# A change to a kernel

A Trainium2 kernel in raw Bass. Each change is traced through the code before it is run; then its result is given, and at the end why.

## The inputs

From the reference program:

~~~python
kernel_name = 'mk_metaformer_d2_conv_nchw1024_r4_d5f992'
~~~

The reference program's inputs, by name, type and shape:

~~~text
x: float32 [4, 256, 24, 24]
L0_conv_global_token: float32 [1, 1, 64]
L0_conv_in_proj_w: float32 [256, 64]
L0_conv_conv_w: float32 [128, 4]
L0_conv_conv_b: float32 [128]
L0_conv_x_proj_w: float32 [36, 128]
L0_conv_dt_proj_w: float32 [128, 4]
L0_conv_dt_proj_b: float32 [128]
L0_conv_A_log: float32 [128, 16]
L0_conv_D: float32 [128]
L0_conv_out_proj_w: float32 [64, 128]
L0_ffn_gate_w: float32 [8, 256]
L0_ffn_w1: float32 [8, 1024, 256]
L0_ffn_w2: float32 [8, 256, 1024]
L1_conv_global_token: float32 [1, 1, 64]
L1_conv_in_proj_w: float32 [256, 64]
L1_conv_conv_w: float32 [128, 4]
L1_conv_conv_b: float32 [128]
L1_conv_x_proj_w: float32 [36, 128]
L1_conv_dt_proj_w: float32 [128, 4]
L1_conv_dt_proj_b: float32 [128]
L1_conv_A_log: float32 [128, 16]
L1_conv_D: float32 [128]
L1_conv_out_proj_w: float32 [64, 128]
L1_ffn_gate_w: float32 [8, 256]
L1_ffn_w13_weight: float32 [8, 1024, 256]
L1_ffn_w2_weight: float32 [8, 256, 512]
~~~

## The kernel

This version passes the check below. Parts that the changes do not touch are left out, as marked.

~~~python
from contextlib import ExitStack, contextmanager
import concourse.bass as bass
from concourse import mybir
F32 = mybir.dt.float32
BF16 = mybir.dt.bfloat16
U32 = mybir.dt.uint32
ALU = mybir.AluOpType
ACT = mybir.ActivationFunctionType
AX = mybir.AxisListType.X
P = 128
BATCH, SIDE = 4, 24
PIX = SIDE * SIDE
TOK = BATCH * PIX
ROWS = 4
PT = ROWS * SIDE
T = 4 * PT
NT = TOK // PT
TPB = PIX // PT
N = 16
TAPS = 4
E = 8
# ... lines 22 to 27 left out
CN = 4
# ... lines 29 to 31 left out
BC = 96
# ... lines 33 to 38 left out
PACKW = _at
@contextmanager
def semaphores(nc):
    made = []
    def new(name):
        made.append(nc.alloc_semaphore(name))
        return made[-1]
    yield new
    nc.clear_and_free_semaphores(made)
    nc.all_engine_barrier()
def wait(eng, sem, count):
    if isinstance(count, int) and count <= 0:
        return
    eng.wait_ge(sem, count)
# ... lines 53 to 57 left out
def layer_norm(nc, m, L, eps, tok=None, loads=()):
    X, ps, ones = m["X"], m["ps"], m["ones_c"]
    seq = tok is not None
    NB = 2 * BATCH if seq else 6
    W = TOK // NB
# ... lines 63 to 68 left out
    def rows(v):
# ... lines 70 to 72 left out
    with ExitStack() as ctx:
        new = ctx.enter_context(semaphores(nc))
        sem = {k: new(f"{L}_{k}") for k in ("mean", "cent", "sq", "var", "ln", "rstd", "norm")}
        sq = ctx.enter_context(nc.sbuf_tensor(f"{L}_sq", [P, 2, 2, W], F32))
        rs = ctx.enter_context(nc.sbuf_tensor(f"{L}_rs", [P, 2, 2, W], F32))
        block = ctx.enter_context(nc.Block())
        @block.sync
        def _(sp):
            for dst, src, s in loads:
                sp.dma_start(dst, src).then_inc(s, 16)
        @block.tensor
        def _(pe):
            for q in range(NB + 1):
                if q < NB:
                    wait(pe, sem["cent"], q - 1)
                    for i in range(2):
                        mm = nc.tensor.matmul(ps[:, q % 2, 0:W], ones[:], X[:, i, q * W:(q + 1) * W],
                                              start=(i == 0), stop=(i == 1))
                    mm.then_inc(sem["mean"], 1)
                if q > 0:
                    b = q - 1
                    pe.wait_ge(sem["sq"], 2 * b + 2)
                    wait(pe, sem["ln"], b - 1)
                    for i in range(2):
                        mm = nc.tensor.matmul(ps[:, 2 + b % 2, 0:W], ones[:], sq[:, b % 2, i, :],
                                              start=(i == 0), stop=(i == 1))
                    mm.then_inc(sem["var"], 1)
        @block.vector
        def _(dve):
            if seq:
                dve.wait_ge(loads[0][2], 16)
                for b in range(BATCH):
                    nc.vector.memset(m["Xn"][:, b * IMG:b * IMG + 1], 0.0)
                    nc.vector.tensor_copy(m["Xn"][:, b * IMG + 1:b * IMG + PAD], tok)
            for q in range(NB + 1):
                if q < NB:
                    dve.wait_ge(sem["mean"], q + 1)
                    nc.vector.tensor_tensor(block_of(q), X[:, :, q * W:(q + 1) * W].rearrange(
                        "p i (h w) -> p i h w", w=IN), both(ps[:, q % 2, 0:W]), ALU.subtract
                        ).then_inc(sem["cent"], 1)
                if q > 0:
                    b = q - 1
                    dve.wait_ge(sem["rstd"], b + 1)
                    nc.vector.tensor_tensor(block_of(b), block_of(b), both(rs[:, b % 2, 0, :]), ALU.mult
                                            ).then_inc(sem["norm"], 1)
        @block.scalar
        def _(act):
            nc.scalar.preload_act_table_set(EXP_LN)
            for q in range(NB + 1):
                if q < NB:
                    act.wait_ge(sem["cent"], q + 1)
                    wait(act, sem["var"], q - 1)
                    for i in range(2):
                        nc.scalar.activation(rows(sq[:, q % 2, i, :]), block_of(q)[:, i], ACT.Square
                                             ).then_inc(sem["sq"], 1)
                if q > 0:
                    b = q - 1
                    act.wait_ge(sem["var"], b + 1)
                    wait(act, sem["norm"], b - 1)
                    nc.scalar.activation(rs[:, b % 2, 1, :], ps[:, 2 + b % 2, 0:W], ACT.Ln, bias=eps
                                         ).then_inc(sem["ln"], 1)
                    act.wait_ge(sem["ln"], b + 1)
                    nc.scalar.activation(rs[:, b % 2, 0, :], rs[:, b % 2, 1, :], ACT.Exp, scale=-0.5
                                         ).then_inc(sem["rstd"], 1)
def softplus_steps(nc, act, pool, sem, s, ps, bias, u, dt, w, k):
    def absolute():
        nc.scalar.activation(s["a"], ps, ACT.Abs, bias=bias).then_inc(sem["abs"], 1)
    def relu():
        nc.scalar.activation(s["r"], ps, ACT.Relu, bias=bias).then_inc(sem["relu"], 1)
# ... lines 142 to 152 left out
    def lost():
        pool.wait_ge(sem["g"], k + 1)
        nc.gpsimd.tensor_tensor(s["a"], s["e"], s["g"], ALU.subtract).then_inc(sem["sum"], 1)
    def add_log():
        pool.wait_ge(sem["l"], k + 1)
        pool.wait_ge(sem["sum"], 3 * k + 1)
        nc.gpsimd.tensor_tensor(s["e"], s["a"], s["l"], ALU.add).then_inc(sem["sum"], 1)
    def add_relu():
        pool.wait_ge(sem["relu"], k + 1)
        pool.wait_ge(sem["sum"], 3 * k + 2)
        nc.gpsimd.tensor_tensor(dt, s["e"], s["r"], ALU.add).then_inc(sem["sum"], 1)
    def times_u():
        pool.wait_ge(sem["sum"], 3 * k + 3)
        nc.gpsimd.tensor_tensor(w, dt, u, ALU.mult).then_inc(sem["w"], 1)
    return (absolute, relu, decayed, plus_one, minus_one, log), (lost, add_log, add_relu, times_u)
def mamba(nc, m, L, wp):
    X, Xn, ps, ident = m["X"], m["Xn"], m["ps"], m["ident"]
    def par(name, rows=P):
# ... lines 171 to 174 left out
    FOLDS = ((0, 1, 0), (1, 1, 1), (2, 0, 0), (3, 0, 1), (4, 0, 2))
    with ExitStack() as ctx:
        new = ctx.enter_context(semaphores(nc))
        def sb(name, shape, dt=F32):
            return ctx.enter_context(nc.sbuf_tensor(f"{L}_{name}", shape, dt))
        sem = {k: new(f"{L}_{k}") for k in
               "u_in z_in u zs xp abs relu e f g l sum w hi r1 mid parts b dbu da scan carry hc y yz out res".split()}
        tsem = {k: new(f"{L}_tok_{k}") for k in ("abs", "relu", "e", "f", "g", "l", "sum", "w")}
# ... lines 183 to 194 left out
        sp = {k: sb("sp_" + k, [P, T]) for k in "arefgl"}
# ... lines 196 to 218 left out
        block = ctx.enter_context(nc.Block())
        @block.tensor
        def _(pe):
            def u_in(t, img, which):
                if 0 in which:
                    wait(pe, sem["relu"], t)
                for k in which:
                    g, j, back = FOLDS[k]
                    mm = nc.tensor.matmul(ua_ps[:, j * (T // 2):(j + 1) * (T // 2)], fold[:, g, :],
                                          column(t, img, back), start=(k in (0, 2)), stop=(k in (1, 4)))
                if 4 in which:
                    mm.then_inc(sem["u_in"], 1)
            def z_in(t, img):
# ... lines 232 to 234 left out
                for j in range(2):
                    mm = nc.tensor.matmul(zb_ps[:, j * (T // 2):(j + 1) * (T // 2)], w_z[:, j, :],
                                          column(t, img, 0), start=True, stop=True)
                mm.then_inc(sem["z_in"], 1)
            def project_bc(t, r):
                pe.wait_ge(sem["u"], t + 1)
                wait(pe, sem["zs"], max(t, 1) if isinstance(t, int) else t)
                nc.tensor.matmul(zb_ps[0:BC, :], par("bc"), u[:, r, :], start=True, stop=True).then_inc(sem["xp"], 1)
# ... lines 243 to 259 left out
            def project_out(t):
                pe.wait_ge(sem["yz"], t + 1)
                for j in range(2):
                    mm = nc.tensor.matmul(zb_ps[:, 0:T // 2], w_out[:, j, :], js(yz[:])[:, j, :],
                                          start=(j == 0), stop=(j == 1))
                mm.then_inc(sem["out"], 1)
# ... lines 266 to 315 left out
        def _(act):
            def steps(t, r):
                return softplus_steps(nc, act, None, sem, {k: v[:] for k, v in sp.items()}, ua_ps, par("dt_b"),
# ... lines 319 to 329 left out
            def b_high(t):
                act.wait_ge(sem["xp"], 2 * t + 1)
                wait(act, sem["r1"], t)
                nc.scalar.copy(hi[0:BC, :], zb_ps[0:BC, :]).then_inc(sem["hi"], 1)
            def b_mid(t):
                act.wait_ge(sem["r1"], t + 1)
                wait(act, sem["parts"], t)
                nc.scalar.copy(mid[0:BC, :], r1[0:BC, :]).then_inc(sem["mid"], 1)
# ... lines 338 to 342 left out
            def decay(t, r, n):
                g = t * N + n
                if n == 0:
                    act.wait_ge(sem["sum"], 3 * t + 3)
# ... lines 347 to 354 left out
            nc.scalar.copy(w_dt[:], bank(0, P)).then_inc(s_tok, 1)
# ... lines 356 to 366 left out
            of_tok = softplus_steps(nc, act, None, tsem, {k: tok[:, 2 + q:3 + q] for q, k in enumerate("arefgl")},
# ... lines 368 to 377 left out
            def tile(t, r, more):
                for n in range(N):
                    decay(t, r, n)
                    if not more:
                        continue
                    if n == A0:
                        b_high(t + 1)
                    if n == A0 + 1:
                        dt_head(t + 1, 1 - r)
                        steps(t + 1, r)[2]()
                    if n == A0 + 2:
                        b_mid(t + 1)
                        steps(t + 1, r)[3]()
                    if n == A0 + 3:
                        steps(t + 1, r)[4]()
                    if n == A1:
                        nc.scalar.preload_act_table_set(LN)
                        steps(t + 1, r)[5]()
                        nc.scalar.preload_act_table_set(SILU)
                        if more == 2:
                            silu_u(t + 2, r)
                        silu_z(t + 1, 1 - r)
                        nc.scalar.preload_act_table_set(EXP_LN)
# ... lines 401 to 406 left out
        def _(dve):
# ... lines 408 to 420 left out
            def times_b(t, r, n):
# ... lines 422 to 426 left out
                nc.vector.tensor_tensor(dbu[:, n % NDBU, :], w[:, r, :], b_ps(n), ALU.mult).then_inc(sem["dbu"], 1)
# ... lines 428 to 436 left out
            def gate(t, r):
# ... lines 438 to 440 left out
                nc.vector.tensor_tensor(yz[:], zs[:, r, :], y_ps[r], ALU.mult).then_inc(sem["yz"], 1)
# ... lines 442 to 448 left out
            nc.vector.tensor_scalar(diagD[:], ident[:], par("D"), None, ALU.mult).then_inc(s_fold, 1)
            dve.wait_ge(s_tok, 4)
            nc.vector.tensor_scalar(ubc[:], m["ones"][:], tok[:, 0:1], None, ALU.mult).then_inc(s_tok, 1)
# ... lines 452 to 456 left out
            nc.vector.tensor_scalar(carry[:, 0, :], bank(5, N), tok[:, 9:10], None, ALU.mult).then_inc(s_tok, 1)
            dve.wait_ge(s_tok, 8)
            def tile(t, r, p, slot, last):
                for n in range(N):
                    if n + 1 < N:
                        times_b(t, r, n + 1)
                    elif not last:
                        times_b(t + 1, 1 - r, 0)
                    scan(t, n, slot)
                    if n == D_GATE and not (isinstance(t, int) and t == 0):
                        gate(t - 1, 1 - r)
                    if n == D_SPLIT and not last:
                        split_one(t + 1, 1 - r, p + 1)
                    if n == D_SPLIT + 2 and not last:
                        split_two(t + 1, 1 - r)
                    if n == D_RES and not (isinstance(t, int) and t == 0):
                        residual(t - 1)
# ... lines 474 to 485 left out
        def _(pool):
            def steps(t, r):
                return softplus_steps(nc, None, pool, sem, {k: v[:] for k, v in sp.items()}, None, None,
# ... lines 489 to 499 left out
            for step in softplus_steps(nc, None, pool, tsem, {k: tok[:, 2 + q:3 + q] for q, k in enumerate("arefgl")},
                                       None, None, tok[:, 0:1], tok[:, 8:9], tok[:, 9:10], 0)[1]:
                step()
            def tile(t, r, p, last):
                for n in range(N):
                    times_c(t, r, p, n)
                    if not last:
                        if n == P0:
                            steps(t + 1, 1 - r)[0]()
                        if n == P1:
                            steps(t + 1, 1 - r)[1]()
                        if n == P1 + 1:
                            wait(pool, sem["da"], t * N)
                            steps(t + 1, 1 - r)[2]()
                        if n == P1 + 2:
                            wait(pool, sem["dbu"], t * N)
                            steps(t + 1, 1 - r)[3]()
# ... lines 517 to 521 left out
        def _(sp_):
            def count(v):
                return v if isinstance(v, int) else sp_.to_reg(v)
            def spread_c(t, r, p):
                spread, stored, split = count(16 * p), count(16 * (p + 1)), count(t + 1)
                used = [count((t - 2) * N + (k + 1) * CN) for k in range(N // CN)]
                sp_.wait_ge(sem["r1"], split)
                for k in range(N // CN):
                    wait(sp_, s_cld[r][k], spread)
                sp_.dma_start(c_rows[r], r1[N:2 * N, :]).then_inc(s_cst[r], 16)
                sp_.wait_ge(s_cst[r], stored)
                for k in range(N // CN):
                    wait(sp_, sem["hc"], used[k])
                    src = c_rows[r, k * CN:(k + 1) * CN, :].rearrange("n t -> (n t)").unsqueeze(0).to_broadcast([P, CN * T])
                    sp_.dma_start(crep[:, r, k * CN:(k + 1) * CN, :].rearrange("p n t -> p (n t)"), src
                                  ).then_inc(s_cld[r][k], 16)
            def pair(p):
                spread_c(2 * p, 0, p)
                spread_c(2 * p + 1, 1, p)
            tile_pairs(sp_, pair)
TS = 128
KT = (2 * TOK + E * (TS - 1)) // TS
NQ = TOK // P
D = 256
KD = (KT + 1) // 2
class Chain:
    def __init__(self, eng, sem):
        self.eng, self.sem, self.n = eng, sem, 0
    def __call__(self, ins):
        self.n += 1
        ins.then_inc(self.sem, 1)
        self.eng.wait_ge(self.sem, self.n)
def route(nc, m, L, gate, grouped):
    ps, iota = m["ps"], m["iota"]
    Xn = m["Xn"][:, 0:2 * TOK].rearrange("p (q i t) -> p q i t", i=2, t=P)
    rows = m["Xn"][:, 0:2 * TOK].rearrange("p (q d) -> p q d", d=D)
    with ExitStack() as ctx:
        new = ctx.enter_context(semaphores(nc))
# ... lines 560 to 567 stand in the diff
        one = sb("one", [P, 4, NQ])
        cnt = sb("cnt", [P, 4, E])
# ... lines 570 to 575 stand in the diff
            return v.unsqueeze(2).to_broadcast([P, NQ, E])
        def per_expert(v):
            return v.unsqueeze(1).to_broadcast([P, NQ, E])
        flat = "p q e -> p (q e)"
        @block.tensor
        def _(pe):
            for q in range(NQ):
                for i in range(2):
                    mm = nc.tensor.matmul(ps[:, 0, q * E:(q + 1) * E], Xn[:, q, i, :],
                                          gate[:, i * E:(i + 1) * E], start=(i == 0), stop=(i == 1))
            mm.then_inc(sem["logit"], 1)
            for q in range(NQ):
                b = 1 + q % 4
                wait(pe, sem["rows_d"] if q % 2 else sem["rows_a"], (q - 4) // 2 + 1 if q >= 4 else 0)
                for i in range(2):
                    mm = nc.tensor.transpose(ps[:, b, i * P:(i + 1) * P], Xn[:, q, i, :], m["ident"][:])
                mm.then_inc(sem["turned"], 1)
            pe.wait_ge(sem["marks"], 1)
# ... lines 594 to 599 stand in the diff
                act.wait_ge(sem["turned"], q + 1)
                nc.scalar.copy(rows[:, q, :], ps[:, 1 + q % 4, 0:D]).then_inc(sem["rows_a"], 1)
            act.wait_ge(sem["ask_e"], 1)
            if grouped:
                nc.scalar.activation(sc[:], sc[:], ACT.Exp).then_inc(sem["expo"], 1)
            else:
                nc.scalar.activation(one[:, 1, :], one[:, 0, :], ACT.Exp).then_inc(sem["expo"], 1)
        @block.vector
        def _(dve):
            link = Chain(dve, sem["chain"])
            for q in range(1, NQ, 2):
                dve.wait_ge(sem["turned"], q + 1)
                nc.vector.tensor_copy(rows[:, q, :], ps[:, 1 + q % 4, 0:D]).then_inc(sem["rows_d"], 1)
            dve.wait_ge(sem["logit"], 1)
            link(nc.vector.tensor_copy(lg[:].rearrange(flat), ps[:, 0, 0:NQ * E]))
            def top(values):
                for q in range(NQ):
                    ins = nc.vector.max(mx[:, q, :], values[:, q, :])
# ... lines 618 to 622 left out
            if not grouped:
                top(lg)
                nc.vector.tensor_tensor(one[:, 0, :], mx[:, :, 1], mx[:, :, 0], ALU.subtract).then_inc(sem["ask_e"], 1)
                dve.wait_ge(sem["expo"], 1)
# ... lines 627 to 629 left out
            else:
                link(nc.vector.tensor_reduce(one[:, 0, :], lg[:], AX, ALU.max))
                nc.vector.tensor_tensor(sc[:], lg[:], per_token(one[:, 0, :]), ALU.subtract).then_inc(sem["ask_e"], 1)
                dve.wait_ge(sem["expo"], 1)
# ... lines 634 to 662 left out
            nc.vector.tensor_tensor(mp[:], tmp[:], ma[:], ALU.subtract).then_inc(sem["marks"], 1)
            dve.wait_ge(sem["rank"], 1)
            K = TOK // TS
            link(nc.vector.tensor_copy(cnt[:, 0, :], ps[:, 6, 0:E]))
            link(nc.vector.tensor_scalar(steps[:, 0:K], iota[:, 0:K], float(TS), None, ALU.mult))
            link(nc.vector.tensor_tensor(big[:, 0:E * K].rearrange("p (e k) -> p e k", e=E),
                                         cnt[:, 0, :].unsqueeze(2).to_broadcast([P, E, K]),
                                         steps[:, 0:K].unsqueeze(1).to_broadcast([P, E, K]), ALU.is_gt))
            link(nc.vector.tensor_reduce(cnt[:, 1, :], big[:, 0:E * K].rearrange("p (e k) -> p e k", e=E), AX, ALU.add))
            link(nc.vector.tensor_tensor_scan(cnt[:, 2, :], m["ones"][:, 0:E], cnt[:, 1, :], 0.0, ALU.mult, ALU.add))
            link(nc.vector.tensor_tensor(cnt[:, 3, :], cnt[:, 2, :], cnt[:, 1, :], ALU.subtract))
            link(nc.vector.tensor_scalar(cnt[:, 3, :], cnt[:, 3, :], float(TS), None, ALU.mult))
            link(nc.vector.tensor_tensor(big[:].rearrange("p (k e) -> p k e", e=E),
                                         cnt[:, 2, :].unsqueeze(1).to_broadcast([P, 2 * KD, E]),
                                         iota[:, 0:2 * KD].unsqueeze(2).to_broadcast([P, 2 * KD, E]), ALU.is_le))
            link(nc.vector.tensor_reduce(tef[:], big[:].rearrange("p (k e) -> p k e", e=E), AX, ALU.add))
            link(nc.vector.tensor_scalar(tef[:], tef[:], float(E - 1), None, ALU.min))
            link(nc.vector.tensor_copy(m["tile_e"][:], tef[:]))
            link(nc.vector.tensor_tensor(sc[:], ps[:, 5, 0:NQ * E].rearrange("p (q e) -> p q e", e=E),
                                         per_expert(cnt[:, 3, :]), ALU.add))
# ... lines 683 to 702 stand in the diff
    HB = FB // 2 if gated else FB
    BF = 4
    NBH = FB // BF
    NBK = 2 * NBH
    AB = 1 if gated else NBH
    with ExitStack() as ctx:
        new = ctx.enter_context(semaphores(nc))
        def sb(name, shape, dt=F32):
            return ctx.enter_context(nc.sbuf_tensor(f"{L}_{name}", shape, dt))
        def sems(name, n=2):
# ... lines 713 to 727 stand in the diff
        def loop(eng, body):
            body(0, 0)
            body(1, 1)
            with eng.Fori(1, (KD - 1) // 2) as p:
                body(2 * p, 0)
                body(2 * p + 1, 1)
            for k in range(2 * ((KD - 1) // 2), KD):
# ... lines 735 to 753 stand in the diff
            for k in range(2 * ((KD - 3) // 2), KD):
                if k + 2 < KD:
# ... lines 756 to 768 stand in the diff
                mm.then_inc(sem["turned"], 1)
            def body(k, r):
                e = [pe.value_load(m["tile_e"][0:1, bass.ds(2 * k + h, 1)], min_val=0, max_val=E - 1)
                     for h in range(tiles(k))]
                pe.wait_ge(sem["xt"], k + 1)
                for h in range(tiles(k)):
                    pe.wait_ge(sem["staged"], 2 * k + h + 1)
                    for b in range(NBH):
                        if gated:
                            wait(pe, sem["up" if b else "act"], (k - 1) * 2 + h + 1)
                        else:
                            wait(pe, sem["act"], (k - 1) * NBK + h * NBH + b + 1)
                        for f in range(BF * b, BF * (b + 1)):
                            for i in range(2):
                                mm = nc.tensor.matmul(
                                    ps[:, h * NBH + b, (f % BF) * TS:(f % BF + 1) * TS],
                                    w1_t[:, h, i, f * P:(f + 1) * P],
                                    xT[:, r, i, h, :], start=(i == 0), stop=(i == 1))
                        mm.then_inc(sem["hid"], 1)
                if not (isinstance(k, int) and k == KD - 1):
                    turn(k + 1, 1 - r)
                wait(pe, sem["yev"], k)
                for h in range(tiles(k)):
                    if gated:
                        pe.wait_ge(sem["up"], 2 * k + h + 1)
                    else:
                        pe.wait_ge(sem["act"], k * NBK + (h + 1) * NBH)
                    for f in range(HB):
                        mm = nc.tensor.matmul(ps[:, 7, h * D:(h + 1) * D], hT[:, r, h, f, :],
                                              w2[:, bass.ds(e[h], 1), f, :].rearrange("p e d -> p (e d)"),
                                              start=(f == 0), stop=(f == HB - 1))
                mm.then_inc(sem["out"], 1)
# ... lines 801 to 805 left out
        def _(act):
            def body(k, r):
                wait(act, sem["out"], k - 1)
                for h in range(tiles(k)):
                    for b in range(AB):
                        act.wait_ge(sem["hid"], k * NBK + h * NBH + b + 1)
                        dst = (gl if gated else hT)[:, r, h, BF * b:BF * (b + 1), :].rearrange("p b t -> p (b t)")
                        nc.scalar.activation(dst, ps[:, h * NBH + b, :], ACT.Silu if gated else ACT.Gelu
                                             ).then_inc(sem["act"], 1)
            loop(act, body)
        @block.vector
        def _(dve):
            def move_x(k, r):
                dve.wait_ge(sem["turned"], k + 1)
                wait(dve, sem["hid"], (k - 1) * NBK)
                nc.vector.tensor_copy(xT[:, r].rearrange("p i h t -> p (i h t)"), ps[:, 6, :]
                                      ).then_inc(sem["xt"], 1)
            def stage(k, h):
                e = dve.value_load(m["tile_e"][0:1, bass.ds(2 * k + h, 1)], min_val=0, max_val=E - 1)
                wait(dve, sem["hid"], (k - 1) * NBK + (h + 1) * NBH)
                nc.vector.tensor_copy(w1_t[:, h].rearrange("p i f -> p (i f)"),
                                      w1[:, bass.ds(e, 1)].rearrange("p e i f -> p (e i f)")).then_inc(sem["staged"], 1)
            def body(k, r):
                n = tiles(k)
                more = tiles(k + 1) if not (isinstance(k, int) and k == KD - 1) else 0
                for h in range(2):
                    if gated and h < n:
                        dve.wait_ge(sem["hid"], k * NBK + h * NBH + 2)
                        dve.wait_ge(sem["act"], 2 * k + h + 1)
                        if h == 0:
                            wait(dve, sem["out"], k - 1)
                        nc.vector.tensor_tensor(hT[:, r, h].rearrange("p b t -> p (b t)"),
                                                gl[:, r, h].rearrange("p b t -> p (b t)"),
                                                ps[:, h * NBH + 1, :], ALU.mult).then_inc(sem["up"], 1)
                    if h < more:
                        stage(k + 1, h)
                if more:
# ... lines 843 to 849 stand in the diff
            for s in loaded[0::2]:
                dve.wait_ge(s, 16)
            for h in range(2):
                stage(0, h)
            loop(dve, body)
def combine(nc, m, L):
    X, ps = m["X"], m["ps"]
    NB = 4
    with ExitStack() as ctx:
        new = ctx.enter_context(semaphores(nc))
        got = ctx.enter_context(nc.sbuf_tensor(f"{L}_got", [P, NB, 2, D], F32))
        mix = ctx.enter_context(nc.sbuf_tensor(f"{L}_mix", [P, NB, 2, D], F32))
# ... lines 862 to 880 stand in the diff
        @block.vector
        def _(dve):
            for q in range(NQ + 1):
                if q < NQ:
                    dve.wait_ge(sem["scaled"], q + 1)
                    wait(dve, sem["turned"], q - NB + 1)
                    nc.vector.scalar_tensor_tensor(out=mix[:, q % NB, 1, :], in0=got[:, q % NB, 1, :],
                                                   scalar=m["p01"][:, 1, q:q + 1], in1=mix[:, q % NB, 0, :],
                                                   op0=ALU.mult, op1=ALU.add).then_inc(sem["mixed"], 1)
                if q > 0:
                    b = q - 1
                    dve.wait_ge(sem["turned"], b + 1)
                    x = X[:, :, b * P:(b + 1) * P]
                    nc.vector.tensor_tensor(x, x, ps[:, b % 4, 0:D].rearrange("p (i t) -> p i t", i=2), ALU.add
                                            ).then_inc(sem["added"], 1)
        @block.tensor
        def _(pe):
            for q in range(NQ):
                pe.wait_ge(sem["mixed"], q + 1)
                wait(pe, sem["added"], q - 3)
                for i in range(2):
                    mm = nc.tensor.transpose(ps[:, q % 4, i * P:(i + 1) * P], mix[:, q % NB, 1, i * P:(i + 1) * P],
                                             m["ident"][:])
                mm.then_inc(sem["turned"], 1)
def program(nc, inputs, out):
    with ExitStack() as ctx:
        def sb(name, shape, dt=F32):
            return ctx.enter_context(nc.sbuf_tensor(name, shape, dt))
        m = {
            "ps": ctx.enter_context(nc.psum_tensor("ps", [P, 8, 512], F32)),
            "X": sb("X", [P, 2, TOK]),
            "Xn": sb("Xn", [P, BATCH * IMG]),
            "ident": sb("ident", [P, P]),
            "ones": sb("ones", [P, P]),
            "ones_c": sb("ones_c", [P, P]),
# ... lines 916 to 966 stand in the diff
                    nc.sbuf_tensor(f"L{layer}_w2", [P, E, HB, D], F32) as w2:
                loaded = [new(f"L{layer}_w{k}") for k in range(2 * E)]
                loads = [(w1[:, e].rearrange("p i f -> p (i f)"), inputs[f"up{layer}"][e], loaded[2 * e]) for e in range(E)] \
                    + [(w2[:, e].rearrange("p b d -> p (b d)"), inputs[f"down{layer}"][e], loaded[2 * e + 1]) for e in range(E)]
                layer_norm(nc, m, f"L{layer}t", 1e-5, loads=loads)
                route(nc, m, f"L{layer}r", gates[:, layer, :], gated)
                experts(nc, m, f"L{layer}e", w1, w2, loaded, F, gated)
            combine(nc, m, f"L{layer}s")
        with nc.Block() as block:
            @block.sync
            def _(eng):
                eng.dma_start(out, m["X"][:]).then_inc(s_out, 16)
                eng.wait_ge(s_out, 16)
def pack(np, g):
    a = np.zeros((P, PACKW), np.float32)
    def put(name, v, r0=0, c0=0):
        a[r0:r0 + v.shape[0], PACK[name][0] + c0:PACK[name][0] + c0 + v.shape[1]] = v
# ... lines 984 to 997 left out
    put("dt_b", g("dt_proj_b").reshape(P, 1))
    put("D", g("D").reshape(P, 1))
    put("A", g("A_log"))
    return a
def host_arrays(np, inputs):
    x = np.asarray(inputs["x"]).reshape(BATCH, 64, 2, 2, PIX)
    arrays = {"x": np.ascontiguousarray(x.transpose(3, 1, 2, 0, 4)).reshape(P, 2, TOK)}
    for l in range(2):
        arrays[f"pack{l}"] = pack(np, lambda k: np.asarray(inputs[f"L{l}_conv_{k}"]))
    arrays["ident"] = np.eye(P, dtype=np.float32)
    sel = np.zeros((BC, N, P), np.float32)
    for r in range(BC):
        if r % 32 < N:
            sel[r, r % 32, :] = 1
    arrays["sel"] = sel
    mask = np.zeros((P, 2), np.float32)
    mask[32:, 0] = -1
# ... lines 1015 to 1021 stand in the diff
        return np.ascontiguousarray(w.transpose(tuple(range(n - 4)) + (n - 1, n - 3, n - 2, n - 4)))
    for l, (up, down) in enumerate((("w1", "w2"), ("w13_weight", "w2_weight"))):
        arrays[f"gate{l}"] = chans_first(np.asarray(inputs[f"L{l}_ffn_gate_w"])).reshape(P, 2 * E)
        arrays[f"up{l}"] = chans_first(np.asarray(inputs[f"L{l}_ffn_{up}"])).reshape(E, P, -1)
        w2 = np.asarray(inputs[f"L{l}_ffn_{down}"])
        w2 = w2.reshape(E, 64, 2, 2, -1, P).transpose(0, 5, 4, 2, 3, 1)
        arrays[f"down{l}"] = np.ascontiguousarray(w2).reshape(E, P, -1)
    return arrays
def kernel(**inputs):
    import numpy as np
    import concourse.bacc as bacc
    from concourse.bass_utils import run_bass_kernel_spmd
    nc = bacc.Bacc("TRN2", target_bir_lowering=False, num_devices=1)
    arrays = host_arrays(np, inputs)
    aps = {k: nc.dram_tensor(f"in_{k}", a.shape, mybir.dt.from_np(a.dtype), kind="ExternalInput").ap()
           for k, a in arrays.items()}
    out = nc.dram_tensor("out", (P, 2, TOK), F32, kind="ExternalOutput").ap()
# ... lines 1039 to 1042 left out
~~~

## The check

Each version is built for the chip and then run in the instruction-level simulator with its race detector on. The run must end, and the outputs must be finite and agree with the reference within bounds. A version can fail by a data race, a semaphore race, a deadlock, NaN or inf, wrong values, a read of memory that it has not written, or a refusal by the build. The simulator fills memory that was never written with NaN and refuses most reads of bytes that still belong to an earlier tile. The race detector takes semaphore waits and drains, with what follows from them, as order. Queue order serves between TensorE's matmuls and transposes, except in the row-tile case below; on another engine it does not order a compute instruction's write after an earlier compute instruction's read, whatever the distance. It also counts as data races, when nothing orders them, two engines on one PSUM bank and 32-partition quadrant, reads included; two matmuls from different row tiles of one tiling mode into one bank and quadrant; and two Pool instructions in which different Q7 cores both read or both write the same 16 partitions, the cores being counted from each operand's start partition. A wait on an engine's compute instruction covers its earlier compute instructions. Most reads of SBUF or PSUM bytes last written under another tensor's name are refused, padding included.

## Change 1, to the kernel above

~~~diff
--- before.py
+++ after.py
@@ -560,8 +560,8 @@
         def sb(name, shape, dt=F32):
             return ctx.enter_context(nc.sbuf_tensor(f"{L}_{name}", shape, dt))
         sem = {k: new(f"{L}_{k}") for k in
-               "logit turned rows_a rows_d expo ask_e marks rank chain slots".split()}
-        s_sent = [new(f"{L}_sent{k}") for k in range(2)]
+               "logit turned rows_a rows_d expo ask_e marks rank chain match map".split()}
+        s_sent = new(f"{L}_sent")
         lg, mx, ixf, ma, mb, sc, mp, tmp = (sb(k, [P, NQ, E]) for k in ("lg", "mx", "ixf", "ma", "mb", "sc", "mp", "tmp"))
         ix = sb("ix", [P, NQ, E], U32)
         g8 = sb("g8", [P, NQ, E])
@@ -570,6 +570,13 @@
         steps = sb("steps", [P, TOK // TS])
         big = sb("big", [P, 2 * KD * E])
         tef = sb("tef", [P, 2 * KD])
+        slot = sb("slot", [P, 2, NQ], U32)
+        part = sb("part", [P, 2, 2, NQ], U32)
+        partf = sb("partf", [P, 2, 2 * NQ])
+        at_p = sb("at_p", [P, 2 * NQ, P], BF16)
+        at_k = sb("at_k", [P, 2 * NQ, KT], BF16)
+        who = sb("who", [P, 2 * NQ, 2, KT], BF16)
+        back = sb("back", [P, 4, KT])
         ones_row = m["ones"][:, 0:NQ]
         block = ctx.enter_context(nc.Block())
         def per_token(v):
@@ -594,6 +601,11 @@
             nc.tensor.matmul(ps[:, 5, 0:NQ * E], m["tri"][:], ma[:].rearrange(flat), start=True, stop=False)
             nc.tensor.matmul(ps[:, 5, 0:NQ * E], m["ones"][:], mp[:].rearrange(flat), start=False, stop=True)
             nc.tensor.matmul(ps[:, 6, 0:E], m["ones"][:], cnt[:, 3, :], start=True, stop=True).then_inc(sem["rank"], 1)
+            pe.wait_ge(sem["match"], 1)
+            for c in range(2 * NQ):
+                mm = nc.tensor.matmul(ps[:, 7, 0:2 * KT], at_p[:, c, :], who[:, c].rearrange("p a k -> p (a k)"),
+                                      start=(c == 0), stop=(c == 2 * NQ - 1))
+            mm.then_inc(sem["map"], 1)
         @block.scalar
         def _(act):
             for q in range(0, NQ, 2):
@@ -683,20 +695,40 @@
             for s, mark in ((0, lg), (1, mb)):
                 link(nc.vector.tensor_tensor(tmp[:], mark[:], sc[:], ALU.mult))
                 link(nc.vector.tensor_reduce(one[:, 2 + s, :], tmp[:], AX, ALU.add))
-                link(nc.vector.tensor_copy(m["slots"][:, s, :], one[:, 2 + s, :]))
-            nc.vector.engine_nop().then_inc(sem["slots"], 1)
-        @block.gpsimd
-        def _(pool):
-            pool.wait_ge(sem["slots"], 1)
-            pool.wait_ge(sem["rows_a"], NQ // 2)
-            pool.wait_ge(sem["rows_d"], NQ // 2)
-            for q in range(NQ):
-                for s in range(2):
-                    nc.gpsimd.indirect_dma_start(
-                        out=m["xs"], out_offset=bass.IndirectOffsetOnAxis(ap=m["slots"][:, s, q:q + 1], axis=0),
-                        in_=rows[:, q, :], in_offset=None).then_inc(s_sent[s], 16)
-            for s in range(2):
-                pool.wait_ge(s_sent[s], 16 * NQ)
+                link(nc.vector.tensor_copy(slot[:, s, :], one[:, 2 + s, :]))
+            link(nc.vector.tensor_scalar(part[:, 0], slot[:], 7, None, ALU.logical_shift_right))
+            link(nc.vector.tensor_scalar(part[:, 1], slot[:], P - 1, None, ALU.bitwise_and))
+            link(nc.vector.tensor_copy(partf[:].rearrange("p a c -> p (a c)"), part[:].rearrange("p a s q -> p (a s q)")))
+            C2 = 2 * NQ
+            nc.vector.tensor_tensor(at_p[:], iota[:].unsqueeze(1).to_broadcast([P, C2, P]),
+                                    partf[:, 1, :].unsqueeze(2).to_broadcast([P, C2, P]), ALU.is_equal)
+            link(nc.vector.tensor_tensor(at_k[:], iota[:, 0:KT].unsqueeze(1).to_broadcast([P, C2, KT]),
+                                         partf[:, 0, :].unsqueeze(2).to_broadcast([P, C2, KT]), ALU.is_equal))
+            nc.vector.tensor_tensor(who[:, :, 0, :], at_k[:], iota[:, 1:C2 + 1].unsqueeze(2).to_broadcast([P, C2, KT]), ALU.mult)
+            nc.vector.tensor_scalar(who[:, :, 1, :], at_k[:], m["row"][:], None, ALU.mult).then_inc(sem["match"], 1)
+            dve.wait_ge(sem["map"], 1)
+            link(nc.vector.tensor_copy(back[:, 3, :], ps[:, 7, KT:2 * KT]))
+            link(nc.vector.scalar_tensor_tensor(out=back[:, 0, :], in0=ps[:, 7, 0:KT], scalar=float(P), in1=back[:, 3, :],
+                                                op0=ALU.mult, op1=ALU.add))
+            link(nc.vector.tensor_scalar(back[:, 1, :], back[:, 0, :], 0.5, None, ALU.is_lt))
+            link(nc.vector.tensor_tensor(back[:, 1, :], back[:, 1, :], m["spare"][:], ALU.mult))
+            link(nc.vector.tensor_scalar(back[:, 0, :], back[:, 0, :], float(-P), None, ALU.add))
+            link(nc.vector.tensor_tensor(back[:, 1, :], back[:, 1, :], back[:, 0, :], ALU.add))
+            link(nc.vector.tensor_copy(m["give"][:], back[:, 1, :]))
+            link(nc.vector.tensor_scalar(back[:, 2, :], back[:, 0, :], float(TOK), None, ALU.is_ge))
+            link(nc.vector.tensor_scalar(back[:, 2, :], back[:, 2, :], float(-TOK), None, ALU.mult))
+            link(nc.vector.tensor_tensor(back[:, 2, :], back[:, 2, :], back[:, 0, :], ALU.add))
+            link(nc.vector.tensor_scalar(back[:, 2, :], back[:, 2, :], 0.0, None, ALU.max))
+            link(nc.vector.tensor_copy(m["take"][:], back[:, 2, :]))
+        @block.sync
+        def _(sp):
+            G = 6
+            for q in range(0, NQ, G):
+                sp.wait_ge(sem["rows_a"], (q + G) // 2)
+                sp.wait_ge(sem["rows_d"], (q + G) // 2)
+                sp.dma_start(m["tok_rows"][q * P:(q + G) * P, :].rearrange("(q p) d -> p q d", p=P), rows[:, q:q + G, :]
+                             ).then_inc(s_sent, 16)
+            sp.wait_ge(s_sent, 16 * (NQ // G))
 def experts(nc, m, L, w1, w2, loaded, F, gated):
     ps, ident = m["ps"], m["ident"]
     FB = F // P
@@ -713,15 +745,15 @@
             return [new(f"{L}_{name}{k}") for k in range(n)]
         s_x, s_y = sems("x"), sems("y")
         sem = {k: new(f"{L}_{k}") for k in
-               "turned xt staged hid act up out yev".split()}
+               "turned xt staged hid act up out yev take give".split()}
         xr = sb("xr", [P, 2, 2, D])
         xT = sb("xT", [P, 2, 2, 2, TS])
         hT = sb("hT", [P, 2, 2, HB, TS])
         gl = sb("gl", [P, 2, 2, HB, TS]) if gated else None
         yt = sb("yt", [P, 2, 2, D])
         w1_t = m["Xn"][:, 0:4 * F].rearrange("p (h i f) -> p h i f", h=2, i=2)
-        xs_v = m["xs"].rearrange("(k h p) d -> k p h d", h=2, p=P)
-        ys_v = m["ys"].rearrange("(k h p) d -> k p h d", h=2, p=P)
+        rows_of = {k: sb(k, [P, 2, 2], U32) for k in ("take", "give")}
+        done = sb("done", [P, 1], U32)
         block = ctx.enter_context(nc.Block())
         def tiles(k):
             return KT % 2 if isinstance(k, int) and k == KD - 1 and KT % 2 else 2
@@ -735,19 +767,27 @@
                 body(k, k % 2)
         def times(k, r):
             return k // 2 + 1 if isinstance(k, int) else (k - r) // 2 + 1
-        @block.sync
-        def _(sp):
+        @block.gpsimd
+        def _(pool):
+            def index(name, k, r):
+                copy, n = rows_of[name], tiles(k)
+                src = m[name][:, bass.ds(2 * k, n)]
+                nc.gpsimd.tensor_tensor(copy[:, r, 0:n], src, src, ALU.bitwise_or).then_inc(sem[name], 1)
+                pool.wait_ge(sem[name], k + 1)
+                nc.gpsimd.tensor_tensor(done[:], copy[:, r, 0:1], copy[:, r, 0:1], ALU.bitwise_or)
+                return [bass.IndirectOffsetOnAxis(ap=copy[:, r, h:h + 1], axis=0) for h in range(n)]
             def load(k, r):
-                wait(sp, sem["turned"], k - 1)
-                sp.dma_start(xr[:, r, :, :], xs_v[bass.ds(k, 1)].rearrange("k p h d -> p (k h) d")
-                             if not isinstance(k, int) else xs_v[k]).then_inc(s_x[r], 16)
+                wait(pool, sem["turned"], k - 1)
+                for h, rows in enumerate(index("take", k, r)):
+                    nc.gpsimd.indirect_dma_start(out=xr[:, r, h, :], out_offset=None, in_=m["tok_rows"], in_offset=rows).then_inc(s_x[r], 16)
             def store(k, r):
-                sp.wait_ge(sem["yev"], k + 1)
-                sp.dma_start(ys_v[bass.ds(k, 1)].rearrange("k p h d -> p (k h) d")
-                             if not isinstance(k, int) else ys_v[k], yt[:, r, :, :]).then_inc(s_y[r], 16)
+                pool.wait_ge(sem["yev"], k + 1)
+                for h, rows in enumerate(index("give", k, r)):
+                    nc.gpsimd.indirect_dma_start(out=m["ys"], out_offset=rows, in_=yt[:, r, h, :],
+                                                 in_offset=None).then_inc(s_y[r], 16)
             load(0, 0)
             load(1, 1)
-            with sp.Fori(0, (KD - 3) // 2) as p:
+            with pool.Fori(0, (KD - 3) // 2) as p:
                 for r in range(2):
                     load(2 * p + r + 2, r)
                     store(2 * p + r, r)
@@ -756,13 +796,13 @@
                     load(k + 2, k % 2)
                 store(k, k % 2)
             for r in range(2):
-                sp.wait_ge(s_y[r], 16 * ((KD - r + 1) // 2))
+                pool.wait_ge(s_y[r], 16 * sum(tiles(k) for k in range(r, KD, 2)))
         @block.tensor
         def _(pe):
             def turn(k, r):
-                pe.wait_ge(s_x[r], 16 * times(k, r))
+                pe.wait_ge(s_x[r], 32 * (times(k, r) - 1) + 16 * tiles(k))
                 wait(pe, sem["xt"], k)
-                for h in range(2):
+                for h in range(tiles(k)):
                     for i in range(2):
                         mm = nc.tensor.transpose(ps[:, 6, (2 * i + h) * P:(2 * i + h + 1) * P],
                                                  xr[:, r, h, i * P:(i + 1) * P], ident[:])
@@ -843,7 +883,7 @@
                     move_x(k + 1, 1 - r)
                 dve.wait_ge(sem["out"], k + 1)
                 if not (isinstance(k, int) and k < 2):
-                    dve.wait_ge(s_y[r], 16 * (times(k, r) - 1))
+                    dve.wait_ge(s_y[r], 32 * (times(k, r) - 1))
                 nc.vector.tensor_copy(yt[:, r, 0:n, :].rearrange("p h d -> p (h d)"), ps[:, 7, 0:n * D]
                                       ).then_inc(sem["yev"], 1)
             move_x(0, 0)
@@ -862,19 +902,16 @@
         s_got = [new(f"{L}_got{k}") for k in range(NB)]
         sem = {k: new(f"{L}_{k}") for k in "scaled mixed turned added".split()}
         block = ctx.enter_context(nc.Block())
-        @block.gpsimd
-        def _(pool):
+        @block.sync
+        def _(sp):
+            ys = m["ys"][0:2 * TOK, :].rearrange("(s q p) d -> q p s d", s=2, p=P)
             for q in range(NQ):
-                wait(pool, sem["mixed"], q - NB + 1)
-                for s in range(2):
-                    nc.gpsimd.indirect_dma_start(
-                        out=got[:, q % NB, s, :], out_offset=None, in_=m["ys"],
-                        in_offset=bass.IndirectOffsetOnAxis(ap=m["slots"][:, s, q:q + 1], axis=0)
-                        ).then_inc(s_got[q % NB], 16)
+                wait(sp, sem["mixed"], q - NB + 1)
+                sp.dma_start(got[:, q % NB, :, :], ys[q]).then_inc(s_got[q % NB], 16)
         @block.scalar
         def _(act):
             for q in range(NQ):
-                act.wait_ge(s_got[q % NB], 32 * (q // NB + 1))
+                act.wait_ge(s_got[q % NB], 16 * (q // NB + 1))
                 wait(act, sem["mixed"], q - NB + 1)
                 nc.scalar.activation(mix[:, q % NB, 0, :], got[:, q % NB, 0, :], ACT.Copy,
                                      scale=m["p01"][:, 0, q:q + 1]).then_inc(sem["scaled"], 1)
@@ -916,51 +953,44 @@
             "sel": sb("sel", [BC, N, P], BF16),
             "mask": sb("mask", [P, 2]),
             "tri": sb("tri", [P, P]),
-            "iota": sb("iota", [P, 64]),
-            "slots": sb("slots", [P, 2, NQ], U32),
+            "iota": sb("iota", [P, P]),
+            "row": sb("row", [P, 1]),
+            "spare": sb("spare", [P, KT]),
+            "take": sb("take", [P, KT], U32),
+            "give": sb("give", [P, KT], U32),
             "p01": sb("p01", [P, 2, NQ]),
             "tile_e": sb("tile_e", [P, 2 * KD], mybir.dt.int32),
-            "xs": nc.dram_tensor("slot_rows", (KD * 2 * TS, D), F32, kind="Internal").ap(),
+            "tok_rows": nc.dram_tensor("tok_rows", (TOK, D), F32, kind="Internal").ap(),
             "c_rows": nc.dram_tensor("c_rows", (2, N, T), F32, kind="Internal").ap(),
-            "ys": nc.dram_tensor("slot_results", (KD * 2 * TS, D), F32, kind="Internal").ap(),
+            "ys": nc.dram_tensor("results", (2 * TOK + KT * TS, D), F32, kind="Internal").ap(),
         }
-        wp = sb("wp", [P, PACKW])
         gates = sb("gates", [P, 2, 2 * E])
-        s_load = [ctx.enter_context(nc.semaphore(f"load{k}")) for k in range(8)]
-        s_zero = ctx.enter_context(nc.semaphore("zeroed"))
+        s_load = [ctx.enter_context(nc.semaphore(f"load{k}")) for k in range(10)]
         s_one = ctx.enter_context(nc.semaphore("one"))
         s_out = ctx.enter_context(nc.semaphore("stored"))
-        with nc.sbuf_tensor("sel_f", [BC, N, P], F32) as sel_f, nc.sbuf_tensor("zero", [P, 2048], F32) as zero, nc.Block() as block:
+        with nc.sbuf_tensor("sel_f", [BC, N, P], F32) as sel_f, nc.Block() as block:
             @block.sync
             def _(eng):
                 loads = [(m["X"][:], inputs["x"]), (m["ident"][:], inputs["ident"]), (sel_f[:], inputs["sel"]),
                          (m["mask"][:], inputs["mask"]),
                          (m["tri"][:], inputs["tri"]), (m["iota"][:], inputs["iota"]), (gates[:, 0, :], inputs["gate0"]),
-                         (gates[:, 1, :], inputs["gate1"])]
+                         (gates[:, 1, :], inputs["gate1"]), (m["row"][:], inputs["row"]), (m["spare"][:], inputs["spare"])]
                 for s, (dst, src) in zip(s_load, loads):
                     eng.dma_start(dst, src).then_inc(s, 16)
-                eng.wait_ge(s_one, 3)
-                rows = 2048 // D * P
-                for a in range(0, KD * 2 * TS, rows):
-                    b = min(a + rows, KD * 2 * TS)
-                    eng.dma_start(m["xs"][a:b, :].rearrange("(p r) d -> p (r d)", p=P), zero[:, 0:(b - a) // P * D]
-                                  ).then_inc(s_zero, 16)
                 for s in s_load:
                     eng.wait_ge(s, 16)
-                eng.wait_ge(s_zero, 16 * -(-KD * 2 * TS // rows))
             @block.vector
             def _(eng):
-                nc.vector.memset(zero[:], 0.0).then_inc(s_one, 1)
                 nc.vector.memset(m["ones"][:], 1.0).then_inc(s_one, 1)
                 nc.vector.memset(m["ones_c"][:], 1.0 / 256).then_inc(s_one, 1)
                 eng.wait_ge(s_load[2], 16)
                 nc.vector.tensor_copy(m["sel"][:], sel_f[:]).then_inc(s_one, 1)
         a, b = PACK["tok"]
         for layer, gated in enumerate((False, True)):
-            with semaphores(nc) as new:
+            with nc.sbuf_tensor(f"L{layer}_wp", [P, PACKW], F32) as wp, semaphores(nc) as new:
                 layer_norm(nc, m, f"L{layer}c", 1e-6, wp[:, a:b],
                            [(wp[:], inputs[f"pack{layer}"], new(f"L{layer}_pack"))])
-            mamba(nc, m, f"L{layer}", wp)
+                mamba(nc, m, f"L{layer}", wp)
             F = 1024
             HB = F // P // (2 if gated else 1)
             with semaphores(nc) as new, nc.sbuf_tensor(f"L{layer}_w1", [P, E, 2, F], F32) as w1, \
@@ -1015,7 +1045,9 @@
     mask[64:, 1] = -1
     arrays["mask"] = mask
     arrays["tri"] = np.triu(np.ones((P, P), np.float32), 1)
-    arrays["iota"] = np.tile(np.arange(64, dtype=np.float32), (P, 1))
+    arrays["iota"] = np.tile(np.arange(P, dtype=np.float32), (P, 1))
+    arrays["row"] = np.arange(P, dtype=np.float32).reshape(P, 1)
+    arrays["spare"] = arrays["row"] + np.arange(KT, dtype=np.float32) * np.float32(TS) + np.float32(2 * TOK + P)
     def chans_first(w):
         w = w.reshape(w.shape[:-1] + (64, 2, 2))
         n = w.ndim
~~~

### Trace

1. The diff, hunk by hunk.
   - Route allocations: semaphores `slots` and two `s_sent` become `match`, `map` and one `s_sent`. New SBUF tensors are `slot`, `part`, `partf`, `at_p`, `at_k`, `who`, `back`.
   - Route TensorE: 36 bf16 matmuls into PSUM bank 7, columns 0:86.
   - Route VectorE and queues: slot numbers are inverted into `m["take"]` and `m["give"]`; the Pool scatter becomes three SP stores to `tok_rows`.
   - Experts: SP loads and stores become Pool indirect DMAs with index copies; `s_x`, `s_y` counts and the `turn` trip count change.
   - Combine: Pool gather becomes an SP load of `ys`; `s_got` goes from 32 to 16 per trip.
   - Program: `xs`, `slots`, `zero`, `s_zero` go; `row`, `spare`, `take`, `give` come; `iota` widens to 128; `wp` becomes per layer.
   - Host: `iota`, `row`, `spare` arrays.

2. Constants. TOK = 2304 and NQ = 18. KT = (4608+1016)//128 = 43, KD = 22, and `tiles(21)` = 1. Bank 7 takes 2·43 = 86 fp32 columns, inside 512.

3. Does the inversion give the right numbers? `slot` is [P,2,18], so c = 18s+q. `part[:, 0]` is slot>>7 and `part[:, 1]` is slot&127. `at_p[:, c, :]` is one-hot in position, and `who` holds c+1 and the token's partition at the tile column. The matmul therefore leaves c+1 and p at [position, tile]. Real slots are unique, so each sum has one nonzero term. Values up to 127 are exact in bf16, and the accumulation is fp32. `back[:, 0]` becomes 128(c+1)+p, then 128c+p, which is s·2304+token.

4. Empty slots. The sum is 0, so `is_lt` 0.5 gives 1 and `back[:, 1]` = spare−128 = 4608+128k+row. The maximum is 4608+42·128+127 = 10111, under 4608+5504 = 10112 rows. These destinations are distinct, so no index repeats within one scatter. For `take`, −128 stays below TOK and `max` 0 makes it row 0, which is written and finite. Values from 2304 to 4607 drop by 2304. The removed zeroing of `xs` is no longer needed, since no unwritten row is gathered.

5. Order on VectorE in route. `at_p` is unlinked, but `at_k` after it is linked. The two `who` writes read only `at_k`, `iota`, `row`. `match` sits on the last, and a wait on it covers `at_p` and the first `who`. TensorE waits `match` ≥ 1 and signals `map` on matmul 36; VectorE waits `map` ≥ 1 before reading bank 7. Every later dependent instruction goes through `link`. `scalar_tensor_tensor` has one PSUM input, `ps[:, 7, 0:KT]`; `back[:, 3]` was first copied to SBUF, as the Trainium skill's PSUM page requires.

6. SP stores. At q=0 the waits are `rows_a` ≥ 3 and `rows_d` ≥ 3, covering rows 0..5; at q=6, 6; at q=12, 9, the totals. Only the full 48 on `s_sent` is waited, so mixed completions do not matter. The last wait protects `Xn` before experts reuses it as `w1_t`.

7. Is the removed `engine_nop` signal missed? Its only waiter, the Pool block, is gone. The final `link` on `m["take"]` waits for completion, and `give` was linked earlier.

8. Expert loads. `load(k)` waits `turned` ≥ k−1, meaning `turn(k-2)` has finished, and that had waited for `s_x[r]`. So both `xr[:, r]` and the index copy `take[:, r]` are free. Trips: load(0) and load(1) do not wait; load(2) waits for 1; the loop p=0..8 loads 2..19; the tail loads 20 and 21. `turn(2)` waits 32·1+32 = 64; `turn(20)` waits 352; `turn(21)` waits 320+16 = 336. Loads on parity 1 total 10·32+16 = 336. No later DMA on the same semaphore starts before the wait on the earlier pair passed.

9. Index copies. `index` writes `copy`, waits its count k+1, then writes `done` and hands the slice to the DMA. The wait also covers the earlier `done`, so its rewrite and its old read of `copy` are ordered. Both ops start at partition 0 with the same Q7 split. For k=21 the slice is `ds(42, 1)`, inside 43.
   Is `bitwise_or` on U32 legal for Pool? Both inputs and output are U32 in SBUF, no PSUM is involved, and the Trainium skill gives Pool exact 32-bit integer add but says nothing about its bitwise ops. No printed line shows a refusal; a doubt remains here.

10. Stores. `store(k)` waits `yev` ≥ k+1. The producer of that waited `s_y[r]` ≥ 32·(times−1): for k=2, 32; for k=20, 320; for k=21, 320. Hence store(k−2) is complete before `yt[:, r]` or `give[:, r]` is rewritten. Final waits are 16·22 = 352 and 16·21 = 336, matching what is issued.

11. Does the single-tile turn expose unwritten PSUM? `turn(21)` writes columns 0:128 and 256:384 of bank 6, while `move_x` copies all 512. The other columns hold turn 20's values under the same tensor `ps`. Clearing written-bits does not clear data, as the Trainium skill's PSUM page states. `xT` h=1 is not used at k=21.

12. Cycle check. Pool now runs the order SP ran: load(k+2), then store(k). load(2) needs `turn(0)`, which needs load(0). store(0) needs `yev` 1, from body 0; its `turn(1)` needs load(1), already issued. VectorE's `yt` wait at k=2 needs store(0), queued earlier than load(4). No cycle appears.

13. Combine. `ys[q]` is [128,2,256] with rows s·2304+128q+p, matching `give`. Each DMA gives 16; q=0 waits 16, q=4 waits 32, q=17 waits 80. Reuse of `got` waits `mixed` ≥ q−3, which follows both readers of trip q−4.

14. Program scope. `wp[:]` is filled by the pack DMA and VectorE waits 16 before the `tok` read; mamba follows the block inside the same scope. `row` and `spare` are fully loaded, with `s_load` of 10 entries matched to 10 loads and all waited. Losing the `s_one` wait leaves the memsets to block exit, the same edge the `sel` copy relied on.

15. Space. In layer 0, route adds 9216+3096+6192+688+288+288+144 = 19912 bytes to about 7.8 KB, roughly 27.7 KB. Experts at that point holds xr 4096 + xT 4096 + hT 16384 + yt 4096 = 28672, so route is not above experts. Experts itself loses `wp` and gains under 1 KB. In mamba growth is about 632 bytes; its total cannot be formed because lines are left out.

16. Weighing. No data race, count mismatch, bound overrun or unwritten read was found. The riskiest new access is the reuse of Pool's index copies under pending indirect DMAs; `wait(pool, sem["turned"], k - 1)` closes it for `take`, and `pool.wait_ge(sem["yev"], k + 1)` for `give`. The leftover doubt is a build refusal of the Pool bitwise op. The forecast is a pass.

Verdict before the run: it passes the check (chance of passing: 71 in 100).

### Result

The version was refused by the build.

~~~text
AssertionError: tensor_tensor on nc.gpsimd: bitwise_or on dt.uint32 tiles has no Pool-engine integer datapath (neuron-cc: NCC_EBIR039 "Integer operation bitwise_or with dtype uint32 not supported on Pool engine"); the 32-bit integer ops there are add, subtract, mult, divide and pow; the bit-vector ops and bypass run on nc.vector.tensor_tensor, mod and abs_max on neither engine's tensor_tensor
  line 770, in experts: @block.gpsimd
  line 788, in _: load(0, 0)
  line 781, in load: for h, rows in enumerate(index("take", k, r)):
  line 775, in index: nc.gpsimd.tensor_tensor(copy[:, r, 0:n], src, src, ALU.bitwise_or).then_inc(sem[name], 1)
~~~

## Trying a fix

Step 9 found this as a doubt: `bitwise_or` on uint32 tiles is refused by Pool at line 775, reached from `load(0, 0)`. The `done` line carries the same slip. Both need a Pool operation that reproduces the row indices; `tensor_copy` supplies it.

~~~diff
--- before.py
+++ after.py
@@ -773,7 +773,7 @@
                 copy, n = rows_of[name], tiles(k)
                 src = m[name][:, bass.ds(2 * k, n)]
-                nc.gpsimd.tensor_tensor(copy[:, r, 0:n], src, src, ALU.bitwise_or).then_inc(sem[name], 1)
+                nc.gpsimd.tensor_copy(copy[:, r, 0:n], src).then_inc(sem[name], 1)
                 pool.wait_ge(sem[name], k + 1)
-                nc.gpsimd.tensor_tensor(done[:], copy[:, r, 0:1], copy[:, r, 0:1], ALU.bitwise_or)
+                nc.gpsimd.tensor_copy(done[:], copy[:, r, 0:1])
                 return [bass.IndirectOffsetOnAxis(ap=copy[:, r, h:h + 1], axis=0) for h in range(n)]
             def load(k, r):
~~~

Both refused operations disappear, and the copies keep their operands, partitions, engine order and semaphore counts. Indices reach at most 10111, so even a conversion through fp32 keeps them exact. No allocation grows. The remaining risk lies in code the refusal hid: the indirect DMAs, their race tracking, the one-tile tail and combine's new loads. The counts of steps 8 and 10 hold, so a pass is more likely than not. Chance of passing: 80 in 100.

The patched version passed the check.

The run confirms that both `tensor_copy` lines build and that the hidden expert and combine code passes the check; the patched version was not run on a chip. The patch cures the fault for the check, with nothing given up and no order added. "Both need a Pool operation that reproduces the row indices" is true of the first line only: no printed line reads `done`. Neither of the two changed lines was tested alone.

## Why change 1 failed

The deciding rule comes from the build's message: Pool's `tensor_tensor` takes only a short list of 32-bit integer operations, and bit-vector operations belong to VectorE. Before the change the printed expert loads and stores were plain SP DMAs, and the Pool DMAs of route and combine took their offsets straight from `m["slots"]`. No Pool compute instruction handled an index there.

On a chip. The build refuses this version, so no program exists and nothing reaches a chip.

The trace in hindsight. Step 9 reached the right line and asked the right question, but left the answer as a doubt because no printed line showed a refusal. Exact integer add on Pool is no evidence for a different operation. Step 16 repeated the doubt and still forecast a pass.

The printed code showed the parts of the fault, though not the rule itself: `U32` on `take`, `give` and `rows_of`, `ALU.bitwise_or`, and `nc.gpsimd`. The route code keeps its own `bitwise_and` and `logical_shift_right` on `nc.vector`. That contrast should have made legality the leading risk.

Step 16 instead named reuse of the index copies as the riskiest access. The patched version keeps the waits it cited and passed. An index needs only to be copied, and its values are small enough for fp32 to hold exactly, so a plain copy was available from the start.

To carry over. When integer work is put on Pool with `tensor_tensor`, check each ALU op and dtype against the ops that engine is known to take. Support for exact 32-bit add does not extend to `bitwise_or`, which the message places on `nc.vector.tensor_tensor`.
